# Routing the raw hot tables through PSUM for the hi/lo split at the head of the DLRM kernel

A Trainium2 kernel in raw Bass, reviewed for correctness before it was run.

## The reference

~~~python
import numpy as np
import jax
import jax.numpy as jnp
def _softmax(x, axis=-1):
    return jax.nn.softmax(x, axis=axis)
def _gelu(x):
    return jax.nn.gelu(x, approximate=True)
def _silu(x):
    return jax.nn.silu(x)
def _sigmoid(x):
    return jax.nn.sigmoid(x)
def _layernorm(x, axis=-1, eps=1e-05):
    m = jnp.mean(x, axis=axis, keepdims=True)
    v = jnp.var(x, axis=axis, keepdims=True)
    return (x - m) / jnp.sqrt(v + eps)
def _scatter_add(tgt, idx, src, axis=0):
    return tgt.at[idx].add(src)
def _segment_sum(src, seg, n):
    return jax.ops.segment_sum(src, seg, n)
kernel_name = 'mk_dlrm_tower_d1_rec_r8_432acd'
def setup_inputs(seed: int=0):
    np.random.seed(seed)
    _w = jnp.asarray
    def _rec_inputs():
        import jax
        import jax.numpy as jnp
        _tk = jax.random.key(seed)
        ids = jnp.stack([jax.random.randint(jax.random.fold_in(_tk, 200 + f), (2048,), 0, v, jnp.int32) for f, v in enumerate([12500, 1250, 12500, 1000, 125000, 12500, 1250, 1250, 1250, 1000, 12500, 1250, 1000, 1250, 1000, 1250, 12500, 12500, 1000, 1250, 1000, 1250, 1000, 1250, 1000, 1250])], axis=1)
        tbl_0 = 0.05 * jax.random.normal(jax.random.fold_in(_tk, 500 + 0), (12500, 128), jnp.float32)
        tbl_1 = 0.05 * jax.random.normal(jax.random.fold_in(_tk, 500 + 1), (1250, 128), jnp.float32)
        tbl_2 = 0.05 * jax.random.normal(jax.random.fold_in(_tk, 500 + 2), (12500, 128), jnp.float32)
        tbl_3 = 0.05 * jax.random.normal(jax.random.fold_in(_tk, 500 + 3), (1000, 128), jnp.float32)
        tbl_4 = 0.05 * jax.random.normal(jax.random.fold_in(_tk, 500 + 4), (125000, 128), jnp.float32)
        tbl_5 = 0.05 * jax.random.normal(jax.random.fold_in(_tk, 500 + 5), (12500, 128), jnp.float32)
        tbl_6 = 0.05 * jax.random.normal(jax.random.fold_in(_tk, 500 + 6), (1250, 128), jnp.float32)
        tbl_7 = 0.05 * jax.random.normal(jax.random.fold_in(_tk, 500 + 7), (1250, 128), jnp.float32)
        tbl_8 = 0.05 * jax.random.normal(jax.random.fold_in(_tk, 500 + 8), (1250, 128), jnp.float32)
        tbl_9 = 0.05 * jax.random.normal(jax.random.fold_in(_tk, 500 + 9), (1000, 128), jnp.float32)
        tbl_10 = 0.05 * jax.random.normal(jax.random.fold_in(_tk, 500 + 10), (12500, 128), jnp.float32)
        tbl_11 = 0.05 * jax.random.normal(jax.random.fold_in(_tk, 500 + 11), (1250, 128), jnp.float32)
        tbl_12 = 0.05 * jax.random.normal(jax.random.fold_in(_tk, 500 + 12), (1000, 128), jnp.float32)
        tbl_13 = 0.05 * jax.random.normal(jax.random.fold_in(_tk, 500 + 13), (1250, 128), jnp.float32)
        tbl_14 = 0.05 * jax.random.normal(jax.random.fold_in(_tk, 500 + 14), (1000, 128), jnp.float32)
        tbl_15 = 0.05 * jax.random.normal(jax.random.fold_in(_tk, 500 + 15), (1250, 128), jnp.float32)
        tbl_16 = 0.05 * jax.random.normal(jax.random.fold_in(_tk, 500 + 16), (12500, 128), jnp.float32)
        tbl_17 = 0.05 * jax.random.normal(jax.random.fold_in(_tk, 500 + 17), (12500, 128), jnp.float32)
        tbl_18 = 0.05 * jax.random.normal(jax.random.fold_in(_tk, 500 + 18), (1000, 128), jnp.float32)
        tbl_19 = 0.05 * jax.random.normal(jax.random.fold_in(_tk, 500 + 19), (1250, 128), jnp.float32)
        tbl_20 = 0.05 * jax.random.normal(jax.random.fold_in(_tk, 500 + 20), (1000, 128), jnp.float32)
        tbl_21 = 0.05 * jax.random.normal(jax.random.fold_in(_tk, 500 + 21), (1250, 128), jnp.float32)
        tbl_22 = 0.05 * jax.random.normal(jax.random.fold_in(_tk, 500 + 22), (1000, 128), jnp.float32)
        tbl_23 = 0.05 * jax.random.normal(jax.random.fold_in(_tk, 500 + 23), (1250, 128), jnp.float32)
        tbl_24 = 0.05 * jax.random.normal(jax.random.fold_in(_tk, 500 + 24), (1000, 128), jnp.float32)
        tbl_25 = 0.05 * jax.random.normal(jax.random.fold_in(_tk, 500 + 25), (1250, 128), jnp.float32)
        _rk = jax.random.fold_in(_tk, 7)
        r_dense_output = -0.000520686 + 1.00062 * jax.random.normal(jax.random.fold_in(_rk, 101), (2048, 128), jnp.float32)
        W_top1 = 0.0405887 * jax.random.normal(jax.random.fold_in(_tk, 801), (607, 512), jnp.float32)
        W_top2 = 0.0441942 * jax.random.normal(jax.random.fold_in(_tk, 802), (512, 256), jnp.float32)
        W_top3 = 0.0625 * jax.random.normal(jax.random.fold_in(_tk, 803), (256, 1), jnp.float32)
        b_top1 = jnp.zeros((512,), jnp.float32)
        b_top2 = jnp.zeros((256,), jnp.float32)
        return (r_dense_output, ids, tbl_0, tbl_1, tbl_2, tbl_3, tbl_4, tbl_5, tbl_6, tbl_7, tbl_8, tbl_9, tbl_10, tbl_11, tbl_12, tbl_13, tbl_14, tbl_15, tbl_16, tbl_17, tbl_18, tbl_19, tbl_20, tbl_21, tbl_22, tbl_23, tbl_24, tbl_25, W_top1, b_top1, W_top2, b_top2, W_top3)
    r_dense_output, ids, tbl_0, tbl_1, tbl_2, tbl_3, tbl_4, tbl_5, tbl_6, tbl_7, tbl_8, tbl_9, tbl_10, tbl_11, tbl_12, tbl_13, tbl_14, tbl_15, tbl_16, tbl_17, tbl_18, tbl_19, tbl_20, tbl_21, tbl_22, tbl_23, tbl_24, tbl_25, W_top1, b_top1, W_top2, b_top2, W_top3 = _rec_inputs()
    def _L0_rec_setup():
        import jax, jax.numpy as jnp
        import numpy as np
        B, NUM_SPARSE, D = (2048, 26, 128)
        key = jax.random.key(seed)
        k1, k2 = jax.random.split(key)
        dense_output = jax.random.normal(k1, (B, D), dtype=jnp.float32)
        embeddings = jax.random.normal(k2, (B, NUM_SPARSE, D), dtype=jnp.float32)
        return {'dense_output': dense_output, 'embeddings': embeddings}
    _L0_rec_all = _L0_rec_setup()
    _L0_rec_in = {k: v for k, v in _L0_rec_all.items() if k in ()}
    del _L0_rec_all
    return {'r_dense_output': r_dense_output, 'ids': ids, 'tbl_0': tbl_0, 'tbl_1': tbl_1, 'tbl_2': tbl_2, 'tbl_3': tbl_3, 'tbl_4': tbl_4, 'tbl_5': tbl_5, 'tbl_6': tbl_6, 'tbl_7': tbl_7, 'tbl_8': tbl_8, 'tbl_9': tbl_9, 'tbl_10': tbl_10, 'tbl_11': tbl_11, 'tbl_12': tbl_12, 'tbl_13': tbl_13, 'tbl_14': tbl_14, 'tbl_15': tbl_15, 'tbl_16': tbl_16, 'tbl_17': tbl_17, 'tbl_18': tbl_18, 'tbl_19': tbl_19, 'tbl_20': tbl_20, 'tbl_21': tbl_21, 'tbl_22': tbl_22, 'tbl_23': tbl_23, 'tbl_24': tbl_24, 'tbl_25': tbl_25, 'W_top1': W_top1, 'b_top1': b_top1, 'W_top2': W_top2, 'b_top2': b_top2, 'W_top3': W_top3}
def reference(r_dense_output, ids, tbl_0, tbl_1, tbl_2, tbl_3, tbl_4, tbl_5, tbl_6, tbl_7, tbl_8, tbl_9, tbl_10, tbl_11, tbl_12, tbl_13, tbl_14, tbl_15, tbl_16, tbl_17, tbl_18, tbl_19, tbl_20, tbl_21, tbl_22, tbl_23, tbl_24, tbl_25, W_top1, b_top1, W_top2, b_top2, W_top3):
    import jax
    import jax.numpy as jnp
    def _L0_rec_ref(dense_output, embeddings):
        import jax, jax.numpy as jnp
        import numpy as np
        B, NUM_SPARSE, D = (2048, 26, 128)
        combined = jnp.concatenate([dense_output[:, None, :], embeddings], axis=1)
        interactions = jnp.einsum('bfd,bgd->bfg', combined, combined)
        F = combined.shape[1]
        iu, ju = jnp.triu_indices(F, k=1)
        interactions_flat = interactions[:, iu, ju]
        return jnp.concatenate([dense_output, interactions_flat], axis=1)
    e = jnp.stack([tbl_0[ids[:, 0]], tbl_1[ids[:, 1]], tbl_2[ids[:, 2]], tbl_3[ids[:, 3]], tbl_4[ids[:, 4]], tbl_5[ids[:, 5]], tbl_6[ids[:, 6]], tbl_7[ids[:, 7]], tbl_8[ids[:, 8]], tbl_9[ids[:, 9]], tbl_10[ids[:, 10]], tbl_11[ids[:, 11]], tbl_12[ids[:, 12]], tbl_13[ids[:, 13]], tbl_14[ids[:, 14]], tbl_15[ids[:, 15]], tbl_16[ids[:, 16]], tbl_17[ids[:, 17]], tbl_18[ids[:, 18]], tbl_19[ids[:, 19]], tbl_20[ids[:, 20]], tbl_21[ids[:, 21]], tbl_22[ids[:, 22]], tbl_23[ids[:, 23]], tbl_24[ids[:, 24]], tbl_25[ids[:, 25]]], axis=1)
    z = _L0_rec_ref(r_dense_output, e)
    z = z.reshape(z.shape[0], -1)
    h = jnp.concatenate([z, r_dense_output], axis=1)
    h = jnp.maximum(h @ W_top1 + b_top1, 0.0)
    h = jnp.maximum(h @ W_top2 + b_top2, 0.0)
    y = h @ W_top3
    return y
_drawn_inputs = setup_inputs
def setup_inputs(seed=0):
    import zlib
    import numpy as np
    out = dict(_drawn_inputs(seed))
    spreads = {'b_top1': (0.0, 0.1), 'b_top2': (0.0, 0.1)}
    factors = {}
    for name, (base, spread) in spreads.items():
        noise = np.random.default_rng([zlib.crc32(name.encode()), seed]).standard_normal(out[name].shape)
        drawn = base * np.exp(spread * noise) if base else spread * noise
        out[name] = jnp.asarray(drawn.astype(out[name].dtype))
    for name, factor in factors.items():
        out[name] = (out[name] * factor).astype(out[name].dtype)
    return out
~~~

## The kernel before

This version passed the check below.

~~~python
import concourse.bass as bass
from concourse import mybir
from contextlib import ExitStack
P = 128
D = 128
GROUP = 4
DUO = 2 * P
HOT_TABLES = ((1000, 8), (1250, 1))
ROWS_P = 125
def dlrm_program(nc, dense_pairs, dense_rows, gather_idx, hot_idx, gathered, small, W1_dense, W1_pairs,
                 b1, W2, b2, w3, out):
    f32, f32r, i32 = mybir.dt.float32, mybir.dt.float32r, mybir.dt.int32
    ALU = mybir.AluOpType
    ACT = mybir.ActivationFunctionType
    batch = out.shape[0]
    DUOS = batch // DUO
    NG, NS = len(gathered), len(small)
    F = 1 + NG + NS
    PAIR = 2
    M = PAIR * (F - 1)
    LANE = P // 2
    MT = LANE + M
    H1, H2 = W1_dense.shape[-1], W2.shape[-1]
    M1, M2 = H1 // P, H2 // P
    PARTS = M1 + M2 + 1
    TILES = 2 * DUOS
    T_GROUPS = TILES * NG // 4
    SLOTS = 5
    G_SIZE = 8
    G_FILLS = DUO // GROUP // G_SIZE
    TILE_J = P // GROUP
    DUO_J = DUO // GROUP
    TILE_FILLS = TILE_J // G_SIZE
    ET_RING = 3
    RING = 4
    ID_RING = 3
    SPREAD_P = ROWS_P // 16 * 16
    BANKS = 5
    TABLE_K = [table.shape[0] // ROWS_P for table in small]
    TABLE_BASE = [sum(TABLE_K[:t]) for t in range(NS)]
    K_KINDS = sorted(set(TABLE_K))
    ROW_BASE = {k: sum(x for x in K_KINDS if x < k) for k in K_KINDS}
    CHUNK_K = 4
    CHUNK_LIST = []
    for t, k in enumerate(TABLE_K):
        pieces = -(-k // CHUNK_K)
        ends = [k * (i + 1) // pieces for i in range(pieces)]
        CHUNK_LIST += [(t, start, end - start) for start, end in zip([0] + ends, ends)]
    CHUNKS = len(CHUNK_LIST)
    HOT_FILLS = -(-NS // 2)
    HEAD_IDS = {1: 1, 3: 2, 5: 3, 7: 4}
    FILL_FIRST = [min(c for c in range(CHUNKS) if CHUNK_LIST[c][0] // 2 == i) for i in range(HOT_FILLS)]
    FILL_LAST = [max(c for c in range(CHUNKS) if CHUNK_LIST[c][0] // 2 == i) for i in range(HOT_FILLS)]
    FIRST = -(-2 * NG // 4) * 4
    KP = 3
    PAIRS = KP * P
    COLUMNS = [range(c, min(c + 4, F)) for c in range(1, F, 4)]
    BLOCKS = [range(1, 3), range(3, 5)] + COLUMNS[1:]
    block_base, rows_so_far = {}, 0
    for block in BLOCKS:
        block_base[block] = rows_so_far
        rows_so_far += len(block) * block[-1]
    assert rows_so_far == PAIRS
    def columns(d):
        return [("C", d, b) for b in range(len(COLUMNS))]
    def splits(d):
        return [("split", d, kp) for kp in range(KP)]
    def parts(d):
        return [("part", d, p) for p in range(PARTS)]
    HALVES = range(2 * DUOS + 1)
    WEIGHT = {"gram": 3, "hot": 2, "C": 1, "split": 1, "part": 4}
    def spread(steps, among):
        total, passed, placed, mixed = sum(WEIGHT[x[0]] for x in among), 0, 0, []
        for x in among:
            mixed.append(x)
            passed += WEIGHT[x[0]]
            while placed < len(steps) and (placed + 1) * total <= passed * (len(steps) + 1):
                mixed.append(steps[placed])
                placed += 1
        return mixed + steps[placed:]
    def turns_of(h):
        return [("T", n) for n in range(T_GROUPS) if 4 * n // NG == h]
    def steps_of(h):
        d, late = divmod(h, 2)
        grams = [("gram", (h - 1) // 2, (h - 1) % 2 * TILE_FILLS + i) for i in range(TILE_FILLS)] if h else []
        if h == TILES:
            rest = parts(DUOS - 2)[M1:]
            return (rest[:1] + grams[:2] + rest[1:2] + grams[2:] + rest[2:] + columns(DUOS - 1) +
                    splits(DUOS - 1) + parts(DUOS - 1))
        turns = turns_of(h)
        hots = [("hot", d + late, c) for c in range(CHUNKS)] if d + late < DUOS else []
        if h == 0:
            return hots[:5] + spread(turns, hots[5:])
        hots = hots[:CHUNKS // 2] if late else hots[CHUNKS // 2:]
        steps = []
        for i in range(TILE_FILLS):
            steps += grams[i:i + 1] + hots[i:i + 1]
        left = hots[TILE_FILLS:]
        if late:
            after = spread(left, parts(d - 1)[:M1]) if d else left
        elif d:
            turned = columns(d - 1) + splits(d - 1)
            after = spread(left, (parts(d - 2)[M1:] if d >= 2 else []) + turned)
        else:
            after = left
        return spread(turns, steps + after)
    STEPS = [step for h in HALVES for step in steps_of(h)]
    def hot_fill(d, c):
        return ("hot", d, FILL_FIRST[CHUNK_LIST[c][0] // 2])
    def place_fills():
        ends = {hot_fill(*step[1:]) if step[0] == "hot" else step: i for i, step in enumerate(STEPS)}
        ended, used, filled, places = [-1] * BANKS, [0] * BANKS, [0] * BANKS, {}
        for i, step in enumerate(STEPS):
            if step[0] == "gram" or (step[0] == "hot" and step[2] not in FILL_FIRST):
                continue
            bank = min(range(BANKS), key=lambda x: ended[x])
            assert ended[bank] < i
            filled[bank] += step[0] != "hot"
            places[step] = (bank, used[bank], filled[bank])
            used[bank] += 1
            ended[bank] = ends[step]
        return places
    PLACE = place_fills()
    def feature_and_tile(n, i):
        return (4 * n + i) % NG, (4 * n + i) // NG
    def gram_number(d, i):
        return d * G_FILLS + i
    def chunk_number(d, c):
        return d * CHUNKS + c
    ctx = ExitStack()
    with ctx:
        def sb(name, shape, dt):
            return ctx.enter_context(nc.sbuf_tensor(name, shape, dt))
        def pb(name, shape, dt):
            return ctx.enter_context(nc.psum_tensor(name, shape, dt))
        def sem(name):
            return ctx.enter_context(nc.semaphore(name))
        def sems(name, n):
            return [sem(f"{name}{i}") for i in range(n)]
        E = sb("E", [P, SLOTS, 4, D], f32)
        ET = sb("ET", [P, ET_RING, TILE_J, 2, F, PAIR], f32)
        tab_hi = sb("tab_hi", [P, sum(TABLE_K), D], f32r)
        tab_lo = sb("tab_lo", [P, sum(TABLE_K), D], f32r)
        one_hot = sb("one_hot", [P, RING, CHUNK_K, DUO], f32r)
        gidx = sb("gidx", [P, TILES * NG], i32)
        oidx = sb("oidx", [P, ID_RING, 2, DUO], i32)
        row_int = sb("row_int", [P, sum(K_KINDS)], i32)
        ident = sb("ident", [P, P], f32)
        second = sb("second", [P, 1], f32)
        S = sb("S", [P, F - 1, 2, DUO_J], f32)
        ZH = sb("ZH", [P, KP * H1 + 2 * H1], f32)
        U = ZH[:, M1 * DUO:M1 * DUO + GROUP * PAIRS].rearrange("p (v r) -> p v r", v=GROUP)
        h1 = ZH[:, 0:M1 * DUO].rearrange("p (m n) -> p m n", m=M1)
        Zp = sb("Zp", [P, 2, KP, DUO], f32r)
        Zp_hi, Zp_lo = Zp[:, 0], Zp[:, 1]
        w1p_hi, w1p_lo = sb("w1p_hi", [P, KP, H1], f32r), sb("w1p_lo", [P, KP, H1], f32r)
        Zd = sb("Zd", [P, DUO], f32)
        dense = sb("dense", [P, 2, DUO], f32)
        w1d_hi, w1d_lo = sb("w1d_hi", [P, H1], f32r), sb("w1d_lo", [P, H1], f32r)
        Zd_hi, Zd_lo = sb("Zd_hi", [P, DUO], f32r), sb("Zd_lo", [P, DUO], f32r)
        h2 = sb("h2", [P, M2, DUO], f32)
        w2 = sb("w2", [P, M1, H2], f32)
        w3s = sb("w3s", [P, M2], f32)
        b1s, b2s = sb("b1s", [P, M1], f32), sb("b2s", [P, M2], f32)
        Y = sb("Y", [1, DUO], f32)
        psB = [pb(f"psB{i}", [P, 512], f32) for i in range(BANKS)]
        psR = pb("psR", [P, 512], f32)
        psG = [pb(f"psG{i}", [P, 512], f32) for i in range(2)]
        raw_ET = ET[:, ET_RING - 1].rearrange("p j h f s -> p (j h f s)")
        raw_S, raw_w2 = S[:, :, :, :].rearrange("p f a j -> p (f a j)"), w2[:, :, :].rearrange("p k n -> p (k n)")
        raw_places = [(raw_ET, 0), (raw_ET, 1), (raw_ET, 2), (ZH, 0), (ZH, 1),
                      (raw_S, 0), (raw_S, 1), (raw_w2, 0), (raw_S[:, 2 * TABLE_K[0] * D:], 0)]
        def raw_table(h):
            tile, i = raw_places[h]
            return tile[0:ROWS_P, i * TABLE_K[h] * D:(i + 1) * TABLE_K[h] * D]
        def table_rows(tab, h):
            return tab[0:ROWS_P, TABLE_BASE[h]:TABLE_BASE[h] + TABLE_K[h]].rearrange("p k d -> p (k d)")
        raw_w1p = ZH[:, 0:KP * H1].rearrange("p (k n) -> p k n", k=KP)
        raw_w1d = ZH[:, KP * H1:].rearrange("p (a n) -> p a n", a=2)
        gidx_in = sems("gidx_in", 2)
        dense_in = sems("dense_in", 2)
        Zd_in = sem("Zd_in")
        oidx_in = sems("oidx_in", ID_RING)
        dense_out = sem("dense_out")
        table_in = sems("table_in", NS)
        w1d_in, w1p_in, weights_in = sem("w1d_in"), sem("w1p_in"), sem("weights_in")
        gathered_in = sems("gathered_in", SLOTS)
        Y_out = sem("Y_out")
        zeroed, ident_ready, row_id_ready = sem("zeroed"), sem("ident_ready"), sem("row_id_ready")
        row_int_ready, second_ready = sem("row_int_ready"), sem("second_ready")
        hi_ready, lo_ready = sem("hi_ready"), sem("lo_ready")
        w1d_ready, w1_hi_ready, w1_lo_ready = sem("w1d_ready"), sem("w1_hi_ready"), sem("w1_lo_ready")
        w1d_hi_ready, w1d_lo_ready = sem("w1d_hi_ready"), sem("w1d_lo_ready")
        Zd_hi_ready, Zd_lo_ready = sem("Zd_hi_ready"), sem("Zd_lo_ready")
        Zp_hi_ready = sem("Zp_hi_ready")
        bank_full, bank_out = sems("bank_full", BANKS), sems("bank_out", BANKS)
        G_full, G_first, G_out = sems("G_full", 2), sems("G_first", 2), sems("G_out", 2)
        G_cleared = sem("G_cleared")
        hot_full, hot_used = sems("hot_full", RING), sems("hot_used", RING)
        def wait_count(eng, sem_, count):
            if count > 0:
                eng.wait_ge(sem_, count)
        def wait_full(eng, fill):
            bank, _, filled = PLACE[fill]
            eng.wait_ge(bank_full[bank], filled)
            return psB[bank], bank_out[bank]
        def wait_empty(eng, fill):
            bank, used, _ = PLACE[fill]
            wait_count(eng, bank_out[bank], used)
            return psB[bank], bank_full[bank]
        def wait_out(eng, fill):
            bank, used, _ = PLACE[fill]
            eng.wait_ge(bank_out[bank], used + 1)
        def load_oidx(queue, n):
            d, first = n // HOT_FILLS, n % HOT_FILLS * 2
            many = min(2, NS - first)
            queue.dma_start(oidx[:, n % ID_RING, 0:many].rearrange("p t n -> p (t n)"),
                            hot_idx[d, first * DUO:(first + many) * DUO].partition_broadcast(P)
                            ).then_inc(oidx_in[n % ID_RING], 16)
        def load_next_oidx(queue, n):
            if n >= ID_RING:
                d, fill = divmod(n - ID_RING, HOT_FILLS)
                m = chunk_number(d, FILL_LAST[fill])
                queue.wait_ge(hot_full[m % RING], m // RING + 1)
            load_oidx(queue, n)
        block = ctx.enter_context(nc.Block())
        @block.gpsimd
        def _(pool):
            for k in K_KINDS:
                nc.gpsimd.iota(row_int[:, ROW_BASE[k]:ROW_BASE[k] + k], pattern=[[1, k]], base=0,
                               channel_multiplier=k).then_inc(row_int_ready, 1)
            nc.gpsimd.memset(ident[:, :], 0.0).then_inc(zeroed, 1)
            pool.wait_ge(zeroed, 1)
            nc.gpsimd.affine_select(out=ident[:, :], in_=ident[:, :], compare_op=ALU.not_equal,
                                    fill=1.0, base=0, pattern=[[-1, P]],
                                    channel_multiplier=1).then_inc(ident_ready, 1)
            pool.wait_ge(ident_ready, 1)
            pool.wait_ge(gidx_in[0], 16)
            for n in range(T_GROUPS):
                if n == FIRST // 4:
                    pool.wait_ge(gidx_in[1], 16)
                if n >= SLOTS:
                    wait_full(pool, ("T", n - SLOTS))
                for i in range(4):
                    nc.gpsimd.indirect_dma_start(
                        E[:, n % SLOTS, i, :], None, gathered[feature_and_tile(n, i)[0]],
                        bass.IndirectOffsetOnAxis(ap=gidx[:, 4 * n + i:4 * n + i + 1], axis=0),
                    ).then_inc(gathered_in[n % SLOTS], 16)
        @block.sync
        def _(sp):
            def load_dense(d):
                sp.dma_start(dense[:, d % 2], dense_pairs[d]).then_inc(dense_in[d % 2], 16)
            def load_table(h):
                rows = small[h].rearrange("(p k) d -> p (k d)", k=TABLE_K[h])
                for part in (slice(0, SPREAD_P), slice(SPREAD_P, ROWS_P)):
                    sp.dma_start(raw_table(h)[part], rows[part]).then_inc(table_in[h], 16)
            def store_rows(d):
                wait_out(sp, ("part", d, PARTS - 1))
                sp.dma_start(out[d * DUO:(d + 1) * DUO].rearrange("(a n) o -> a (n o)", a=1),
                             Y[:, :]).then_inc(Y_out, 16)
            sp.dma_start(gidx[:, 0:FIRST], gather_idx[:, 0:FIRST]).then_inc(gidx_in[0], 16)
            load_oidx(sp, 0)
            for h in range(NS):
                load_table(h)
                if h == 2:
                    load_dense(0)
                if h in HEAD_IDS:
                    load_next_oidx(sp, HEAD_IDS[h])
            sp.dma_start(gidx[:, FIRST:], gather_idx[:, FIRST:]).then_inc(gidx_in[1], 16)
            load_dense(1)
            def load_weights():
                sp.wait_ge(lo_ready, NS)
                sp.dma_start(raw_w1d, W1_dense.rearrange("a p n -> p a n")).then_inc(w1d_in, 16)
                sp.dma_start(raw_w1p, W1_pairs.rearrange("(k p) n -> p k n", k=KP)).then_inc(w1p_in, 16)
                sp.dma_start(w2[:, :, :], W2.rearrange("(k p) n -> p k n", p=P)).then_inc(weights_in, 16)
                sp.dma_start(b1s[:, :], b1).then_inc(weights_in, 16)
                sp.dma_start(b2s[:, :], b2).then_inc(weights_in, 16)
                sp.dma_start(w3s[:, :], w3).then_inc(weights_in, 16)
                sp.dma_start(Zd[:, :], dense_rows[0]).then_inc(Zd_in, 16)
            for h in HALVES:
                for step in steps_of(h):
                    if step == ("hot", 0, FILL_LAST[HOT_FILLS + 1 - ID_RING]):
                        load_weights()
                    elif step[0] == "gram" and step[2] == G_FILLS - 1 and step[1] + 2 < DUOS:
                        sp.wait_ge(dense_out, step[1] + 1)
                        load_dense(step[1] + 2)
                    elif step[0] == "part" and step[2] == PARTS - 1:
                        store_rows(step[1])
            sp.wait_ge(Y_out, 16 * DUOS)
        @block.tensor
        def _(pe):
            def turn_gathered(n):
                pe.wait_ge(gathered_in[n % SLOTS], 64 * (n // SLOTS + 1))
                bank, full = wait_empty(pe, ("T", n))
                for i in range(4):
                    turned = nc.tensor.transpose(bank[:, i * P:(i + 1) * P],
                                                 E[:, n % SLOTS, i, :], ident[:, :])
                turned.then_inc(full, 1)
            def hot_chunk(d, c):
                m, bank = chunk_number(d, c), psB[PLACE[hot_fill(d, c)][0]]
                t, k0, many = CHUNK_LIST[c]
                if c in FILL_FIRST:
                    wait_empty(pe, hot_fill(d, c))
                if d == 0 and k0 == 0:
                    pe.wait_ge(hi_ready, t + 1)
                pe.wait_ge(hot_full[m % RING], m // RING + 1)
                for tab in (tab_hi, tab_lo):
                    if d == 0 and k0 == 0 and tab is tab_lo:
                        pe.wait_ge(lo_ready, t + 1)
                    for i in range(many):
                        product = nc.tensor.matmul(
                            bank[:, t % 2 * DUO:(t % 2 + 1) * DUO], tab[0:ROWS_P, TABLE_BASE[t] + k0 + i, :],
                            one_hot[0:ROWS_P, m % RING, i, :],
                            start=(k0 + i == 0 and tab is tab_hi),
                            stop=(k0 + i == TABLE_K[t] - 1 and tab is tab_lo))
                product.then_inc(hot_used[m % RING], 1)
            def wait_ET(tile):
                last = {}
                for fill in ([("T", n) for n in range(tile * NG // 4, ((tile + 1) * NG - 1) // 4 + 1)] +
                             [("hot", tile // 2, c) for c in FILL_FIRST]):
                    bank, used, _ = PLACE[fill]
                    last[bank] = max(last.get(bank, 0), used + 1)
                for bank, count in last.items():
                    pe.wait_ge(bank_out[bank], count)
                pe.wait_ge(dense_out, tile // 2 + 1)
            def gram_fill(d, i):
                g, tile = gram_number(d, i), 2 * d + i // TILE_FILLS
                if i % TILE_FILLS == 0:
                    wait_ET(tile)
                wait_count(pe, G_out[g % 2], g // 2)
                for a in range(G_SIZE):
                    j = i % TILE_FILLS * G_SIZE + a
                    for q in range(GROUP // PAIR):
                        two = ET[:, tile % ET_RING, j, q].rearrange("p f s -> p (f s)")
                        gram = nc.tensor.matmul(psG[g % 2][q * LANE:q * LANE + M, a * M:(a + 1) * M],
                                                two[:, 0:M], two[:, PAIR:], start=True, stop=True)
                gram.then_inc(G_full[g % 2], 1)
            def turn_columns(d, b):
                if b == 0:
                    for g in (gram_number(d, G_FILLS - 2), gram_number(d, G_FILLS - 1)):
                        pe.wait_ge(G_out[g % 2], g // 2 + 1)
                bank, full = wait_empty(pe, ("C", d, b))
                for i, c in enumerate(COLUMNS[b]):
                    turned = nc.tensor.transpose(bank[0:DUO_J, i * P:i * P + MT], S[0:MT, c - 1, d % 2, :],
                                                 ident[0:MT, 0:MT])
                turned.then_inc(full, 1)
            def turn_pairs(d, kp):
                if kp == 0:
                    last = {}
                    for b in range(len(COLUMNS)):
                        bank, used, _ = PLACE["C", d, b]
                        last[bank] = used + 1
                    for bank, count in last.items():
                        pe.wait_ge(bank_out[bank], count)
                bank, full = wait_empty(pe, ("split", d, kp))
                for v in range(GROUP):
                    turned = nc.tensor.transpose(bank[:, v * DUO_J:(v + 1) * DUO_J],
                                                 U[0:DUO_J, v, kp * P:(kp + 1) * P], ident[0:DUO_J, 0:DUO_J])
                turned.then_inc(full, 1)
            def perceptron_part(d, p):
                bank, full = wait_empty(pe, ("part", d, p))
                def written(other):
                    wait_out(pe, ("part", d, other))
                if p < M1:
                    cols = slice(p * P, (p + 1) * P)
                    if p == 0:
                        pe.wait_ge(Zd_lo_ready, d + 1)
                    for w, z in ((w1d_hi, Zd_hi), (w1d_hi, Zd_lo), (w1d_lo, Zd_hi)):
                        nc.tensor.matmul(bank[:, 0:DUO], w[:, cols], z[:, :],
                                         start=(w is w1d_hi and z is Zd_hi), stop=False)
                    for kp in range(KP):
                        if p == 0:
                            wait_out(pe, ("split", d, kp))
                        for w, z in ((w1p_hi, Zp_hi), (w1p_hi, Zp_lo), (w1p_lo, Zp_hi)):
                            layer = nc.tensor.matmul(bank[:, 0:DUO], w[:, kp, cols], z[:, kp, :],
                                                     start=False, stop=(kp == KP - 1 and w is w1p_lo))
                elif p < M1 + M2:
                    cols = slice((p - M1) * P, (p - M1 + 1) * P)
                    for q in range(M1):
                        if p == M1:
                            written(q)
                        layer = nc.tensor.matmul(bank[:, 0:DUO], w2[:, q, cols], h1[:, q, :],
                                                 start=(q == 0), stop=(q == M1 - 1))
                else:
                    for q in range(M2):
                        written(M1 + q)
                        layer = nc.tensor.matmul(bank[0:1, 0:DUO], w3s[:, q:q + 1], h2[:, q, :],
                                                 start=(q == 0), stop=(q == M2 - 1))
                layer.then_inc(full, 1)
            pe.wait_ge(ident_ready, 1)
            for h in HALVES:
                if h == 1:
                    pe.wait_ge(G_cleared, 2)
                if h == 3:
                    pe.wait_ge(weights_in, 16 * 4)
                    pe.wait_ge(w1d_lo_ready, 1)
                    pe.wait_ge(w1_lo_ready, 1)
                for step in steps_of(h):
                    if step[0] == "T":
                        turn_gathered(step[1])
                    elif step[0] == "hot":
                        hot_chunk(step[1], step[2])
                    elif step[0] == "gram":
                        gram_fill(step[1], step[2])
                    elif step[0] == "C":
                        turn_columns(*step[1:])
                    elif step[0] == "split":
                        turn_pairs(*step[1:])
                    elif step[0] == "part":
                        perceptron_part(*step[1:])
        def gram_samples(g, q):
            return psG[g % 2][0:MT, 0:G_SIZE * M].rearrange("p (a f s) -> p f a s", a=G_SIZE, s=PAIR)[:, :, :, q]
        def gram_rows(d, i):
            return S[0:MT, :, d % 2, i * G_SIZE:(i + 1) * G_SIZE]
        def on_scalar(b):
            return b % 2 == 0
        def empty_columns(eng, d, b):
            bank, emptied = wait_full(eng, ("C", d, b))
            for block in BLOCKS:
                if block[0] not in COLUMNS[b]:
                    continue
                n, high, base = len(block), block[-1], block_base[block]
                at = block[0] - COLUMNS[b][0]
                turned = bank[0:DUO_J, at * P:(at + n) * P].rearrange(
                    "p (c h f s) -> p h s f c", c=n, h=2, s=PAIR)[:, :, :, 0:high]
                rows = U[0:DUO_J, :, base:base + n * high].rearrange("p (h s) (f c) -> p h s f c", h=2, c=n)
                copied = nc.scalar.copy(rows, turned) if eng is nc.scalar else nc.vector.tensor_copy(rows, turned)
            copied.then_inc(emptied, 1)
        def pairs_as_rows(d, kp):
            return psB[PLACE["split", d, kp][0]][:, 0:DUO]
        def empty_part(eng, d, p):
            bank, emptied = wait_full(eng, ("part", d, p))
            if p == PARTS - 1:
                if d:
                    eng.wait_ge(Y_out, 16 * d)
                done = nc.scalar.copy(Y[:, :], bank[0:1, 0:DUO])
            else:
                bias = b1s[:, p:p + 1] if p < M1 else b2s[:, p - M1:p - M1 + 1]
                dst = h1[:, p, :] if p < M1 else h2[:, p - M1, :]
                if eng is nc.scalar:
                    done = nc.scalar.activation(dst, bank[:, 0:DUO], ACT.Relu, bias=bias)
                else:
                    done = nc.vector.tensor_scalar(dst, bank[:, 0:DUO], bias, 0.0, ALU.add, ALU.max)
            done.then_inc(emptied, 1)
        @block.scalar
        def _(act):
            def round_table(h):
                act.wait_ge(table_in[h], 32)
                nc.scalar.copy(table_rows(tab_hi, h), raw_table(h)).then_inc(hi_ready, 1)
            def round_W1():
                act.wait_ge(w1p_in, 16)
                nc.scalar.copy(w1p_hi[:, :, :], raw_w1p).then_inc(w1_hi_ready, 1)
                act.wait_ge(w1d_ready, 1)
                nc.scalar.copy(w1d_hi[:, :], raw_w1d[:, 0, :]).then_inc(w1d_hi_ready, 1)
            def features(tile, f, n):
                return ET[:, tile % ET_RING].rearrange("p j h f s -> p f j h s")[:, f:f + n]
            def empty_gathered(n):
                bank, emptied = wait_full(act, ("T", n))
                if 4 * n % (2 * NG) < 4:
                    place_dense(4 * n // (2 * NG))
                for tile in sorted({feature_and_tile(n, i)[1] for i in range(4)}):
                    places = [i for i in range(4) if feature_and_tile(n, i)[1] == tile]
                    i, many = places[0], len(places)
                    copied = nc.scalar.copy(
                        features(tile, 1 + feature_and_tile(n, i)[0], many),
                        bank[:, i * P:(i + many) * P].rearrange(
                            "p (f j h s) -> p f j h s", f=many, h=2, s=PAIR))
                copied.then_inc(emptied, 1)
            def place_dense(d):
                act.wait_ge(dense_in[d % 2], 16 * (d // 2 + 1))
                for half in range(2):
                    placed = nc.scalar.copy(ET[:, (2 * d + half) % ET_RING, :, :, 0],
                                            dense[:, d % 2, half * P:(half + 1) * P].rearrange(
                                                "p (j h s) -> p j h s", h=2, s=PAIR))
                placed.then_inc(dense_out, 1)
            def empty_hot(d, c):
                m, bank = chunk_number(d, c), PLACE[hot_fill(d, c)][0]
                act.wait_ge(hot_used[m % RING], m // RING + 1)
                first = CHUNK_LIST[c][0] // 2 * 2
                many = min(2, NS - first)
                for half in range(2):
                    copied = nc.scalar.copy(
                        features(2 * d + half, 1 + NG + first, many),
                        psB[bank][:, 0:many * DUO].rearrange(
                            "p (f t j h s) -> p t f j h s", f=many, t=2, h=2, s=PAIR)[:, half])
                copied.then_inc(bank_out[bank], 1)
            def empty_gram_first(d, i):
                g = gram_number(d, i)
                act.wait_ge(G_full[g % 2], g // 2 + 1)
                nc.scalar.copy(gram_rows(d, i), gram_samples(g, 0)).then_inc(G_first[g % 2], 1)
            def round_pairs(d, kp):
                wait_full(act, ("split", d, kp))
                if kp == 0 and d:
                    wait_full(act, ("part", d - 1, M1 - 1))
                if kp == 0:
                    act.wait_ge(Zd_in, 16 * (d + 1))
                    nc.scalar.copy(Zd_hi[:, :], Zd[:, :]).then_inc(Zd_hi_ready, 1)
                nc.scalar.copy(Zp_hi[:, kp, :], pairs_as_rows(d, kp)).then_inc(Zp_hi_ready, 1)
            def load_Zd(d):
                wait_full(act, ("part", d - 1, M1 - 1))
                act.dma_start(Zd[:, :], dense_rows[d]).then_inc(Zd_in, 16)
            for h in range(2):
                round_table(h)
            rounded_tables = 2
            for h in HALVES:
                if h == 1:
                    act.wait_ge(lo_ready, NS)
                if h == 2:
                    round_W1()
                    act.wait_ge(w1d_lo_ready, 1)
                    act.wait_ge(w1_lo_ready, 1)
                if h == 3:
                    act.wait_ge(weights_in, 16 * 4)
                    act.wait_ge(w1_lo_ready, 1)
                for step in steps_of(h):
                    if step[0] == "T":
                        empty_gathered(step[1])
                    elif step[0] == "hot":
                        if step[1] == 0 and step[2] % 2 == 0 and rounded_tables < NS:
                            round_table(rounded_tables)
                            rounded_tables += 1
                        if step[2] in FILL_LAST:
                            empty_hot(step[1], step[2])
                            n = step[1] * HOT_FILLS + FILL_LAST.index(step[2]) + ID_RING
                            if max(HEAD_IDS.values()) < n < DUOS * HOT_FILLS:
                                load_next_oidx(act, n)
                    elif step[0] == "gram":
                        empty_gram_first(step[1], step[2])
                    elif step[0] == "C" and on_scalar(step[2]):
                        empty_columns(nc.scalar, *step[1:])
                    elif step[0] == "split":
                        round_pairs(*step[1:])
                    elif step[0] == "part" and step[2] % 2 == 0:
                        empty_part(nc.scalar, *step[1:])
                        if step[2] == M1 and step[1] + 1 < DUOS:
                            load_Zd(step[1] + 1)
        @block.vector
        def _(dve):
            def build_one_hot(m):
                d, c = m // CHUNKS, m % CHUNKS
                t, k0, many = CHUNK_LIST[c]
                n = d * HOT_FILLS + t // 2
                if c in FILL_FIRST:
                    dve.wait_ge(oidx_in[n % ID_RING], 16 * (n // ID_RING + 1))
                wait_count(dve, hot_used[m % RING], m // RING)
                row = ROW_BASE[TABLE_K[t]] + k0
                ids = oidx[0:ROWS_P, n % ID_RING, t % 2, :].unsqueeze(1).to_broadcast([ROWS_P, many, DUO])
                rows = psR[0:ROWS_P, row:row + many].unsqueeze(2).to_broadcast([ROWS_P, many, DUO])
                nc.vector.tensor_tensor(one_hot[0:ROWS_P, m % RING, 0:many], ids, rows,
                                        ALU.is_equal).then_inc(hot_full[m % RING], 1)
            def split_table(h):
                dve.wait_ge(hi_ready, h + 1)
                nc.vector.tensor_tensor(table_rows(tab_lo, h), raw_table(h), table_rows(tab_hi, h).bitcast(f32),
                                        ALU.subtract).then_inc(lo_ready, 1)
            def split_W1():
                dve.wait_ge(w1d_in, 16)
                nc.vector.tensor_tensor(raw_w1d[:, 0, :], raw_w1d[:, 0, :], raw_w1d[:, 1, :],
                                        ALU.add).then_inc(w1d_ready, 1)
                dve.wait_ge(w1_hi_ready, 1)
                nc.vector.tensor_tensor(w1p_lo[:, :, :], raw_w1p, w1p_hi[:, :, :].bitcast(f32),
                                        ALU.subtract).then_inc(w1_lo_ready, 1)
                dve.wait_ge(w1d_hi_ready, 1)
                nc.vector.tensor_tensor(w1d_lo[:, :], raw_w1d[:, 0, :], w1d_hi[:, :].bitcast(f32),
                                        ALU.subtract).then_inc(w1d_lo_ready, 1)
            def empty_gram(d, i):
                g = gram_number(d, i)
                dve.wait_ge(G_first[g % 2], g // 2 + 1)
                mine = second[0:MT, :].bitcast(i32).unsqueeze(2).to_broadcast([MT, F - 1, G_SIZE])
                nc.vector.copy_predicated(gram_rows(d, i), mine, gram_samples(g, 1)).then_inc(G_out[g % 2], 1)
            def split_pairs(d, kp):
                if kp == 0:
                    dve.wait_ge(Zd_hi_ready, d + 1)
                    nc.vector.tensor_tensor(Zd_lo[:, :], Zd[:, :], Zd_hi[:, :].bitcast(f32),
                                            ALU.subtract).then_inc(Zd_lo_ready, 1)
                dve.wait_ge(Zp_hi_ready, KP * d + kp + 1)
                split = nc.vector.tensor_tensor(Zp_lo[:, kp, :], pairs_as_rows(d, kp),
                                                Zp_hi[:, kp, :].bitcast(f32), ALU.subtract)
                split.then_inc(bank_out[PLACE["split", d, kp][0]], 1)
            for psum in psG:
                nc.vector.memset(psum[:, :], 0.0).then_inc(G_cleared, 1)
            dve.wait_ge(ident_ready, 1)
            nc.vector.tensor_reduce(second[:, :], ident[:, :].rearrange("p (x s) -> p x s", s=PAIR)[:, :, 1],
                                    mybir.AxisListType.X, ALU.add).then_inc(second_ready, 1)
            dve.wait_ge(second_ready, 1)
            dve.wait_ge(row_int_ready, len(K_KINDS))
            nc.vector.tensor_copy(psR[:, 0:sum(K_KINDS)], row_int[:, :]).then_inc(row_id_ready, 1)
            dve.wait_ge(row_id_ready, 1)
            for m in range(RING):
                build_one_hot(m)
                if m % 2:
                    split_table(m // 2)
            built_tables = 2
            for h in HALVES:
                if h == 2:
                    split_W1()
                for step in steps_of(h):
                    if step[0] == "hot":
                        m = chunk_number(step[1], step[2]) + RING
                        if m < DUOS * CHUNKS:
                            build_one_hot(m)
                        if step[1] == 0 and step[2] % 2 == 0 and built_tables < NS:
                            split_table(built_tables)
                            built_tables += 1
                    elif step[0] == "gram":
                        empty_gram(step[1], step[2])
                    elif step[0] == "C" and not on_scalar(step[2]):
                        empty_columns(nc.vector, *step[1:])
                    elif step[0] == "split":
                        split_pairs(*step[1:])
                    elif step[0] == "part" and step[2] % 2 == 1:
                        empty_part(nc.vector, *step[1:])
_TABLES = 26
def kernel(**inputs):
    import numpy as _np
    import concourse.bacc as _bacc
    from concourse import mybir as _mybir
    from concourse.bass_utils import run_bass_kernel_spmd as _run
    x = {name: _np.asarray(a) for name, a in inputs.items()}
    batch = x["ids"].shape[0]
    small = [t for rows, many in HOT_TABLES
             for t in [t for t in range(_TABLES) if x[f"tbl_{t}"].shape[0] == rows][:many]]
    gathered = [t for t in range(_TABLES) if t not in small]
    duos = batch // DUO
    ids = x["ids"].reshape(duos, GROUP, 2, 32, _TABLES).transpose(0, 2, 3, 1, 4)
    ids = ids.reshape(duos, 2, P, _TABLES)
    gather_idx = ids[:, :, :, gathered].transpose(2, 0, 1, 3).reshape(P, duos * len(gathered) * 2)
    hot_idx = ids[:, :, :, small].reshape(duos, DUO, len(small)).transpose(0, 2, 1)
    dense = x["r_dense_output"].reshape(duos, DUO, D)
    dense_rows = dense.transpose(0, 2, 1)
    dense_pairs = dense.reshape(duos, GROUP, DUO // GROUP, D).transpose(0, 3, 2, 1).reshape(duos, D, DUO)
    order = [0] + [1 + t for t in gathered + small]
    F = len(order)
    first = _np.cumsum([0] + [F - 1 - a for a in range(F)])
    W1 = x["W_top1"]
    blocks = [(1, 3), (3, 5)] + [(c, min(c + 4, F)) for c in range(5, F, 4)]
    rows = []
    for low, high in blocks:
        for f in range(high - 1):
            for c in range(low, high):
                a, b = sorted((order[f], order[c]))
                rows.append(W1[128 + int(first[a]) + b - a - 1] if f < c else _np.zeros_like(W1[0]))
    arrays = {
        "dense_pairs": dense_pairs,
        "dense_rows": dense_rows,
        "gather_idx": gather_idx,
        "hot_idx": hot_idx.reshape(duos, len(small) * DUO),
        "W1_dense": _np.stack([W1[:128], W1[-128:]]),
        "W1_pairs": _np.stack(rows),
        "b1": x["b_top1"].reshape(-1, 128).T,
        "W2": x["W_top2"],
        "b2": x["b_top2"].reshape(-1, 128).T,
        "w3": x["W_top3"].reshape(-1, 128).T,
    }
    for t in range(_TABLES):
        arrays[f"tbl_{t}"] = x[f"tbl_{t}"]
    arrays = {name: _np.ascontiguousarray(a) for name, a in arrays.items()}
    nc = _bacc.Bacc("TRN2", target_bir_lowering=False, num_devices=1)
    aps = {name: nc.dram_tensor(name, a.shape, _mybir.dt.from_np(a.dtype), kind="ExternalInput").ap()
           for name, a in arrays.items()}
    out = nc.dram_tensor("out", (batch, 1), _mybir.dt.float32, kind="ExternalOutput").ap()
    dlrm_program(nc, aps["dense_pairs"], aps["dense_rows"], aps["gather_idx"], aps["hot_idx"],
                 [aps[f"tbl_{t}"] for t in gathered], [aps[f"tbl_{t}"] for t in small],
                 aps["W1_dense"], aps["W1_pairs"], aps["b1"], aps["W2"], aps["b2"], aps["w3"], out)
    result = _run(nc, [arrays], core_ids=[0])
    return result.results[0]["out"]
~~~

## The change

At the start, each hot table is split into a rounded high part and a low remainder, and VectorE formed the remainder from two SBUF inputs. VectorE's second SBUF read interface is shared with GpSimd, which is issuing the gathers at that time. The change has ScalarE also copy the raw table into PSUM banks that are idle at the head: the two gram banks, plus the upper half of the row-id bank for the 1250-row table. VectorE then subtracts with one PSUM and one SBUF input, and the gram banks are cleared after the last split instead of at the start.

~~~diff
--- before.py
+++ after.py
@@ -172,8 +172,14 @@
                       (raw_S, 0), (raw_S, 1), (raw_w2, 0), (raw_S[:, 2 * TABLE_K[0] * D:], 0)]
         def raw_table(h):
             tile, i = raw_places[h]
             return tile[0:ROWS_P, i * TABLE_K[h] * D:(i + 1) * TABLE_K[h] * D]
+        def raw_pieces(h):
+            cols = TABLE_K[h] * D
+            pieces = [(psG[0][0:ROWS_P, :], slice(0, 512)), (psG[1][0:ROWS_P, :], slice(512, 1024))]
+            if cols > 1024:
+                pieces.append((psR[0:ROWS_P, DUO:DUO + cols - 1024], slice(1024, cols)))
+            return pieces
         def table_rows(tab, h):
             return tab[0:ROWS_P, TABLE_BASE[h]:TABLE_BASE[h] + TABLE_K[h]].rearrange("p k d -> p (k d)")
         raw_w1p = ZH[:, 0:KP * H1].rearrange("p (k n) -> p k n", k=KP)
         raw_w1d = ZH[:, KP * H1:].rearrange("p (a n) -> p a n", a=2)
@@ -187,9 +193,9 @@
         gathered_in = sems("gathered_in", SLOTS)
         Y_out = sem("Y_out")
         zeroed, ident_ready, row_id_ready = sem("zeroed"), sem("ident_ready"), sem("row_id_ready")
         row_int_ready, second_ready = sem("row_int_ready"), sem("second_ready")
-        hi_ready, lo_ready = sem("hi_ready"), sem("lo_ready")
+        hi_ready, raw_ready, lo_ready = sem("hi_ready"), sem("raw_ready"), sem("lo_ready")
         w1d_ready, w1_hi_ready, w1_lo_ready = sem("w1d_ready"), sem("w1_hi_ready"), sem("w1_lo_ready")
         w1d_hi_ready, w1d_lo_ready = sem("w1d_hi_ready"), sem("w1d_lo_ready")
         Zd_hi_ready, Zd_lo_ready = sem("Zd_hi_ready"), sem("Zd_lo_ready")
         Zp_hi_ready = sem("Zp_hi_ready")
@@ -446,8 +452,12 @@
         def _(act):
             def round_table(h):
                 act.wait_ge(table_in[h], 32)
                 nc.scalar.copy(table_rows(tab_hi, h), raw_table(h)).then_inc(hi_ready, 1)
+                wait_count(act, lo_ready, h)
+                for place, cols in raw_pieces(h):
+                    copied = nc.scalar.copy(place, raw_table(h)[:, cols])
+                copied.then_inc(raw_ready, 1)
             def round_W1():
                 act.wait_ge(w1p_in, 16)
                 nc.scalar.copy(w1p_hi[:, :, :], raw_w1p).then_inc(w1_hi_ready, 1)
                 act.wait_ge(w1d_ready, 1)
@@ -549,10 +559,17 @@
                 nc.vector.tensor_tensor(one_hot[0:ROWS_P, m % RING, 0:many], ids, rows,
                                         ALU.is_equal).then_inc(hot_full[m % RING], 1)
             def split_table(h):
                 dve.wait_ge(hi_ready, h + 1)
-                nc.vector.tensor_tensor(table_rows(tab_lo, h), raw_table(h), table_rows(tab_hi, h).bitcast(f32),
-                                        ALU.subtract).then_inc(lo_ready, 1)
+                dve.wait_ge(raw_ready, h + 1)
+                for place, cols in raw_pieces(h):
+                    split = nc.vector.tensor_tensor(table_rows(tab_lo, h)[:, cols], place,
+                                                    table_rows(tab_hi, h)[:, cols].bitcast(f32), ALU.subtract)
+                split.then_inc(lo_ready, 1)
+            def clear_G():
+                dve.wait_ge(lo_ready, NS)
+                for psum in psG:
+                    nc.vector.memset(psum[:, :], 0.0).then_inc(G_cleared, 1)
             def split_W1():
                 dve.wait_ge(w1d_in, 16)
                 nc.vector.tensor_tensor(raw_w1d[:, 0, :], raw_w1d[:, 0, :], raw_w1d[:, 1, :],
                                         ALU.add).then_inc(w1d_ready, 1)
@@ -575,10 +592,8 @@
                 dve.wait_ge(Zp_hi_ready, KP * d + kp + 1)
                 split = nc.vector.tensor_tensor(Zp_lo[:, kp, :], pairs_as_rows(d, kp),
                                                 Zp_hi[:, kp, :].bitcast(f32), ALU.subtract)
                 split.then_inc(bank_out[PLACE["split", d, kp][0]], 1)
-            for psum in psG:
-                nc.vector.memset(psum[:, :], 0.0).then_inc(G_cleared, 1)
             dve.wait_ge(ident_ready, 1)
             nc.vector.tensor_reduce(second[:, :], ident[:, :].rearrange("p (x s) -> p x s", s=PAIR)[:, :, 1],
                                     mybir.AxisListType.X, ALU.add).then_inc(second_ready, 1)
             dve.wait_ge(second_ready, 1)
@@ -600,8 +615,10 @@
                             build_one_hot(m)
                         if step[1] == 0 and step[2] % 2 == 0 and built_tables < NS:
                             split_table(built_tables)
                             built_tables += 1
+                            if built_tables == NS:
+                                clear_G()
                     elif step[0] == "gram":
                         empty_gram(step[1], step[2])
                     elif step[0] == "C" and not on_scalar(step[2]):
                         empty_columns(nc.vector, *step[1:])
~~~

## The check

The check is the build for the chip, then a run in the instruction-level simulator with its race detector on. The run must end, and the outputs must be finite and agree with the reference within bounds. The ways it can end:

A. it passes
B. a data race: two accesses to the same memory (SBUF, PSUM or DRAM) that nothing orders, a PSUM bank conflict among them
C. a semaphore race: a wait that different increments can meet, or an increment or clear that is not ordered with a wait and can change what the wait sees
D. deadlock or hang: instructions wait on each other for ever, whether the build finds the cycle, the simulator stops, or the run times out
E. NaN or inf turns up in an output or on the way
F. wrong values: finite, but they differ from the reference by more than the check allows
G. a read of memory that was never written or still holds another tile's data, or an access out of bounds
H. the build refuses the kernel: no space, an operand or instruction that the hardware rules do not allow, or a check of the builder such as low-precision accumulation
I. the chip stops the program with an error

## The review, before the run

**Sizes.** `TABLE_K` is eight 8s and one 10. A 1000-row table has 1024 columns, so it fills `psG[0]` and `psG[1]`. Table 8 has 1280 columns, and its third piece is `psR[0:125, 256:512]`. Row ids occupy `psR` columns 0 to 17, so no bytes overlap. Source and destination shapes match in all three pieces. Each VectorE subtract has one PSUM input, and PSUM writes are fp32.

**psG reuse.** ScalarE writes piece h after `wait_count(act, lo_ready, h)`, so splits 0 to h-1 are done. VectorE reads after `dve.wait_ge(raw_ready, h + 1)`. The increment sits on the last copy or subtract of each loop, which in-order engines make sufficient, and the passing code already relies on this. Safe.

**Clearing.** `clear_G` waits `lo_ready >= 9` and runs once, at hot chunk 12 of the first half. It gives `G_cleared` its two increments. PE waits for 2 at `h == 1`, before the first gram. The never-written lanes that the gram copies read still hold zeros. Safe.

**Deadlock.**
- Tables 0 and 1 are rounded before the loop. VectorE's preamble performs split 0 after chunks 0 and 1 and split 1 after chunks 2 and 3, without needing PE.
- In the loop, ScalarE rounds table h at chunk 2(h-2) and needs split h-1, which is at chunk 2(h-3) on VectorE.
- That split follows `build_one_hot(2(h-3)+4)`, which needs PE to have used chunk 2(h-3). Only earlier steps feed that.
- Table 8's load on sync follows the wait for chunk 7 to be built, which is also early. No cycle.

**Raw staging.** `lo_ready` now follows `raw_ready`, so the later overwrites of `ET`, `S`, `ZH` and `w2` remain ordered after both ScalarE reads.

**Semaphores.** `raw_ready` has one producer and nine increments. `lo_ready` still has nine, all from VectorE. Nothing is cleared.

**Numerics.** An fp32 copy followed by the same subtraction gives the same remainder. No new unwritten read appears.

**psR, the least trusted place.** Until now only VectorE touched this bank. `build_one_hot` reads it for every chunk through `rows = psR[0:ROWS_P, row:row + many]`. The new code adds a ScalarE write to the same bank, for table 8 only.
- ScalarE reaches it at chunk 12, after `lo_ready >= 8`, which is the end of split 7.
- VectorE performs split 7 at chunk 10. Before split 8 it runs `build_one_hot(15)` at chunk 11 and `build_one_hot(16)` at chunk 12. Both read `psR`.
- ScalarE's last waits before the write are `empty_hot(0, 11)`, meaning chunk 11 used, the `hot_full` wait for chunk 11, the `bank_full` wait of `empty_gathered(2)`, `table_in[8]` and `lo_ready >= 8`. None implies that chunks 15 or 16 were built.
- Conversely, `raw_ready >= 9` is waited for only inside split 8, after both builds.

So a ScalarE write and two VectorE reads on partitions 0 to 124 of one bank have no ordering. The Trainium skill's PSUM page states that two engines on one bank and quadrant collide even at disjoint columns, and that ordering must go by bank and quadrant.

The overlap in time is also plausible. After split 7, two 512-column copies take about 1.1 us and the `psR` copy about 0.4 us more. Build 15 handles 1024 elements in about 1.2 us, and build 16 follows with 768. If ScalarE has its high copy done, the write lands across these reads.

Every other bank shared by two engines is handed over by a semaphore. `wait_count(act, lo_ready, h)` covers `psG` but not `psR`. A byte-only detector would let this through; one that treats a bank as the unit reports it.

Chances: A 0.30, B 0.62, C 0.01, D 0.02, E 0.01, F 0.01, G 0.01, H 0.01, I 0.01.

Forecast: B.

## The result

The version failed with a data race.

~~~text
PsumBankConflict: PSUM bank conflict (core 0): Activation WRITE(psR) and the earlier DVE READ(psR) both use PSUM bank 5, partitions 0-31, and nothing orders them: the earlier instruction is DVE instruction #35 and engine Activation is only synchronized with DVE instructions through #33. Two engines may not access one 2048-byte PSUM bank within the same 32-partition quadrant at the same time, reads included and whether or not their bytes overlap (here partitions 0-124 on DVE and 0-124 on Activation): the bank is one single-ported RAM per partition and the hardware does not arbitrate. On trn2 the NEFF runs to completion and NRT reports TRAINIUM_NC_ERROR_TYPE_PSUM_COLLISION (NRT_EXEC_COMPLETED_WITH_ERR, code 1004), a colliding read can return corrupted data and a colliding Activation or DVE write is mostly dropped; measured for every pairing of a PE write, an Activation read or write and a DVE read or write in one block, clean across quadrants and across banks. Order the two with a semaphore wait, or put them on different banks. (neuron-cc's scheduler fences such pairs, in a pass concourse does not run; Tile serializes the accesses to each PSUM bank.)
Prior Instruction I-5872 : DVE TensorTensor wait:S[hot_used0]>=4 out=[dt.float32r@one_hot_set:[[4096, 125], [1, 768]]] in=[dt.int32@oidx_set+512:[[1536, 125], [0, 3], [1, 256]], dt.float32@psR_set+8:[[512, 125], [1, 3], [0, 256]]] op=AluOpType.is_equal  update:S[hot_full0]++1
Current Instruction I-5090 : ACT TensorCopy out=[dt.float32@psR_set+256:[[512, 125], [1, 256]]] in=[dt.float32@S_set+3072:[[3328, 125], [1, 256]]]  update:S[raw_ready]++1
~~~

## The repair

A later version passed the same check. Against the failing version:

~~~diff
--- before.py
+++ after.py
@@ -175,10 +175,8 @@
             return tile[0:ROWS_P, i * TABLE_K[h] * D:(i + 1) * TABLE_K[h] * D]
         def raw_pieces(h):
             cols = TABLE_K[h] * D
-            pieces = [(psG[0][0:ROWS_P, :], slice(0, 512)), (psG[1][0:ROWS_P, :], slice(512, 1024))]
-            if cols > 1024:
-                pieces.append((psR[0:ROWS_P, DUO:DUO + cols - 1024], slice(1024, cols)))
-            return pieces
+            pieces = [(psG[i][0:ROWS_P, :], slice(i * 512, (i + 1) * 512)) for i in range(2)]
+            return pieces + [(raw_table(h)[:, 1024:], slice(1024, cols))] if cols > 1024 else pieces
         def table_rows(tab, h):
             return tab[0:ROWS_P, TABLE_BASE[h]:TABLE_BASE[h] + TABLE_K[h]].rearrange("p k d -> p (k d)")
         raw_w1p = ZH[:, 0:KP * H1].rearrange("p (k n) -> p k n", k=KP)
@@ -454,7 +452,7 @@
                 act.wait_ge(table_in[h], 32)
                 nc.scalar.copy(table_rows(tab_hi, h), raw_table(h)).then_inc(hi_ready, 1)
                 wait_count(act, lo_ready, h)
-                for place, cols in raw_pieces(h):
+                for place, cols in raw_pieces(h)[0:2]:
                     copied = nc.scalar.copy(place, raw_table(h)[:, cols])
                 copied.then_inc(raw_ready, 1)
             def round_W1():
~~~

## Which parts matter

Each of these was run through the same check:

- only the part of the repair at lines 178 to 181 (from `pieces = [(psG[0][0:ROWS_P, :], slice(0, 512)), (psG[1][0:ROWS_P, :], `) of the failing version: failed with a data race ("RaceCondition: Single-core race (core 0) / WRITE(S) without proper synchronization with prior op READ(S) which is Activation instruction #37, but this WRITE is only synchronized with Activation instructions through #32. / Prior Instruction I-5086 : ACT TensorCopy wait:S[table_in8]>=32 out=[dt.float32r@tab_hi_set+8192:[[9472, 125], [1, 1280]]] in=[dt.float32@S_set+2048:[[3328, 125], [1, 1280]]]  update:S[hi_ready]++1")
- only the part of the repair at lines 457 to 457 (from `for place, cols in raw_pieces(h):`) of the failing version: read memory that it had not written, or went out of bounds ("RuntimeError: Attempt to read data for psum tensor psR (id: 6) accessed memory that's uninitialized")

## Why

The fault is the third piece in `raw_pieces`: `pieces.append((psR[0:ROWS_P, DUO:DUO + cols - 1024], slice(1024, cols)))`. Only table 8 has more than 1024 columns (10 × 128 = 1280), so only table 8 makes ScalarE write `psR`. VectorE reads that bank in every `build_one_hot`, through `rows = psR[0:ROWS_P, row:row + many]`. The bytes are disjoint, columns 0 to 17 against 256 to 511. The bank and the partitions are the same.

The trips can be counted. The eight 1000-row tables give chunks 0 to 15, and table 8 gives chunks 16, 17 and 18 with 3, 3 and 4 rows. Both engines handle table 8 at hot chunk 12 of the first half. At that step VectorE first runs `build_one_hot(m)` with m = 12 + 4 = 16, and only then `split_table(8)`.

The message fits chunk 16:
- it waits for `hot_used0` to reach 4, which is 16 // 4;
- it covers 768 elements, 3 × 256;
- it reads `psR` from column 8, which is `ROW_BASE[10]`.

Counting VectorE's compute instructions from 1:
- the reduce and the row-id copy are #1 and #2;
- the preamble's four builds and two splits are #3 to #10;
- chunk 0 starts at #11, and from there through chunk 11 each even chunk adds a build and two subtracts and each odd chunk adds one build.

Chunk 10 is therefore #31 to #33, and #33 is the last subtract of split 7. Build 15 is #34 and build 16 is #35.

ScalarE's last order against VectorE is `wait_count(act, lo_ready, h)` with h = 8, met by #33. This is the message's "only synchronized with DVE instructions through #33". In the other direction, `dve.wait_ge(raw_ready, h + 1)` comes after #35, so it cannot hold the read back. The `psG` pieces are safe under the same waits because, before `clear_G`, VectorE touches those banks only inside the splits, and `clear_G` comes after the last split.

The repair has two parts, and both are needed. `raw_pieces` now gives table 8's last 256 columns as `raw_table(h)[:, 1024:]`, so VectorE reads them from SBUF. The loop in `round_table` stops at `raw_pieces(h)[0:2]`, so ScalarE copies only the two `psG` pieces.

- With the first part alone, ScalarE copies those SBUF columns onto themselves. The run failed on a WRITE(S) not ordered after ScalarE's own read of S in the high copy.
- With the second part alone, nothing writes the upper half of `psR` but VectorE still reads it. The run failed on uninitialized `psR`.

Together they are a cure, not a silencing: `psR` again belongs to VectorE alone. The price is that one 256-column subtract takes two SBUF inputs again. The gram-bank staging and `clear_G` were kept unchanged and passed.

By the code, build 15 (#34) is as unordered as build 16, though the message names only #35. The evidence does not show whether the accesses would overlap in time; the report rests on the missing order.

## On a chip

Yes, if the write and a read overlap in time: the Trainium skill's "PSUM — Partial Sum Buffer" page reports that a ScalarE access and a VectorE access on one bank and quadrant raise `PSUM_COLLISION` (status 1004), and that colliding reads mostly return wrong data. Here that could corrupt the row ids compared in `build_one_hot`, and so the one-hot rows. The page and the tool message support the collision; no chip run of this kernel is shown.

## The review in hindsight

The review named the fault and the right letter. What decided it was taking `psR` as one bank with two users and listing ScalarE's waits before its write: "None implies that chunks 15 or 16 were built." It then checked the other direction, that `raw_ready >= 9` is waited for only after both builds. The tool's #33 and #35 are the end of split 7 and build 16, which the review placed at chunks 10 and 12.

One weakness is the weight left on passing, 0.30. After showing that no order exists in either direction, the review turned to "The overlap in time is also plausible" and to whether a detector might look only at bytes. The message needs only the missing order, and the bank rule the review had just cited already made the disjoint columns irrelevant.

## What to carry to other kernels

When a change parks data in the unused columns of a PSUM bank, treat the whole bank × quadrant as shared and list every access to it by another engine. A wait that orders the staged buffer's own reuse need not order the bank's older readers: find the last read issued before the other engine's wait and the last one that the semaphore covers. When a piece list is used by both a producer and a consumer, change both sides together; here either half of the repair alone failed.
